# A change to a kernel

A Trainium2 kernel in raw Bass. Each change is traced through the code before it is run; then its result is given, and at the end why.

## The kernel

This version passes the check below. Parts that the changes do not touch are left out, as marked.

~~~python
from contextlib import ExitStack
import numpy as np
import concourse.bass as bass
from concourse import mybir
ALU = mybir.AluOpType
ACT = mybir.ActivationFunctionType
AX = mybir.AxisListType
F32, F16, BF16, I32 = mybir.dt.float32, mybir.dt.float16, mybir.dt.bfloat16, mybir.dt.int32
P = 128
WSCALE = 1024.0
KBOOST = 32.0
EPS = 1e-5
# ... lines 13 to 15 left out
class Signal:
    def __init__(self, sem, name, per):
        self.sem, self.name, self.per, self.seen = sem, name, per, {}
    def up(self, I, n=1):
        self.seen[I.id] = self.seen.get(I.id, 0) + n
        return self.sem, n
    def at(self, I, n):
# ... lines 23 to 33 stand in the diff
class PsumPlan:
    def __init__(self, pools, sections, tiles_of, outer, slow):
        slots = [s for p in pools.values() for s in p]
        self.tile, fills, frees = {}, dict.fromkeys(slots, 0), dict.fromkeys(slots, 0)
        self.per_loop = {}
        for sec in sections:
            turn = {p: {s: n - len(slots_) for n, s in enumerate(slots_)} for p, slots_ in pools.items()}
            now = 0
            open_until = dict.fromkeys(slots, -1)
            last_step = {(step[1].id, key): n for n, step in enumerate(sec.steps["PE"]) for key, _, _ in tiles_of(step)}
            f0, e0 = dict(fills), dict(frees)
            for n, step in enumerate(sec.steps["PE"]):
                for key, pool, n_free in tiles_of(step):
                    if n_free is None:
                        s = self.tile[(sec.name, step[1].id) + key][0]
                    else:
                        s = min((s for s in turn[pool] if open_until[s] <= n), key=turn[pool].get)
                        open_until[s] = last_step[(step[1].id, key)]
                    turn[pool][s] = now = now + 1
                    if key[0] in slow:
                        turn[pool][s] += slow[key[0]]
                    if n_free is None:
                        continue
                    self.tile[(sec.name, step[1].id) + key] = (s, fills[s], frees[s], n_free)
                    fills[s] += 1
                    frees[s] += n_free
            rounds = sec.loop[1] - sec.loop[0] if sec.loop else 1
            self.per_loop[sec.name] = {s: (fills[s] - f0[s], frees[s] - e0[s]) for s in slots}
            for s in slots:
                fills[s] = f0[s] + rounds * (fills[s] - f0[s])
                frees[s] = e0[s] + rounds * (frees[s] - e0[s])
        self.per_outer = {s: (fills[s], frees[s]) for s in slots}
ENGINES = ("PE", "ACT", "DVE", "POOL", "SP")
def woven(order, **streams):
    found = {}
    for engine in ENGINES:
        found[engine] = []
        for word in (order if isinstance(order, str) else order[engine]).split():
            stream, step = word.split(".")
            kind, *r = step.split(",")
            if stream in streams:
                found[engine].append((kind, streams[stream], *[int(v) for v in r]))
    return found
def joined(*parts):
    return {engine: [step for part in parts for step in part[engine]] for engine in ENGINES}
class Phase:
    def __init__(self, nc, ctx, name, counts, pools, sections, tiles_of, outer=1, slow={}):
        self.nc, self.ctx, self.name, self.counts = nc, ctx, name, counts
        self.sections, self.outer = sections, outer
        self.plan = PsumPlan(pools, sections, tiles_of, outer, slow)
        self.signals = {}
        slots = [s for p in pools.values() for s in p]
        self.full = {s: ctx.enter_context(nc.semaphore(f"{name}_full_{s}")) for s in slots}
        self.free = {s: ctx.enter_context(nc.semaphore(f"{name}_free_{s}")) for s in slots}
    def new_signal(self, name):
        s = Signal(self.ctx.enter_context(self.nc.semaphore(f"{self.name}_{name}")), name,
                   self.counts.get((self.name, name), 1))
        self.signals[name] = s
        return s
    def start_credits(self, eng):
        for s in list(self.signals.values()):
            eng.sem_inc(s.sem, 1)
        for s in list(self.full.values()) + list(self.free.values()):
            eng.sem_inc(s, 1)
    def measured(self):
        out = {}
        for n, s in self.signals.items():
            seen = set(s.seen.values())
            assert len(seen) == 1, (n, s.seen)
            out[(self.name, n)] = seen.pop()
        return out
# ... lines 105 to 109 left out
class Walk:
    def __init__(self, phase, eng, name, batches_per_outer=0):
        self.ph, self.eng, self.name, self.bpo = phase, eng, name, batches_per_outer
    def run(self, steps, layer=None):
        for sec in self.ph.sections:
            if sec.loop:
                with self.eng.Fori(sec.loop[0], sec.loop[1]) as i:
                    self.body(sec, steps, i, layer)
            else:
                self.body(sec, steps, None, layer)
    def body(self, sec, steps, i, layer):
        self.sec, self.i, self.layer = sec, i, layer
        for step in sec.steps[self.name]:
            kind, I, *args = step
# ... lines 124 to 130 stand in the diff
            steps[kind](I, *args)
    def _count(self, s, base, which):
        v = base
# ... lines 134 to 138 left out
    def is_full(self, *key):
        s, fills, _, _ = self.ph.plan.tile[(self.sec.name, self.I.id) + key]
        return At((self.ph.full[s], self._count(s, fills, 0) + 2), fills)
    def is_free(self, *key):
        s, _, frees, _ = self.ph.plan.tile[(self.sec.name, self.I.id) + key]
        return At((self.ph.free[s], self._count(s, frees, 1) + 1), frees)
    def is_drained(self, *key):
        s, _, frees, n_free = self.ph.plan.tile[(self.sec.name, self.I.id) + key]
# ... lines 147 to 162 left out
    for _ in range(3):
# ... lines 164 to 179 left out
    base = ((idx + f32(0.4 * Dh)) / f32(1.4 * Dh)).astype(np.float64)
    power = ((t - T // 2) / f32(window // 2)).astype(np.float64)
    scale = base[None, :] ** power[:, None]
    scale = np.concatenate([scale, scale], -1)
# ... lines 184 to 197 left out
def full_attention_phase(nc, counts, x, w_qkv, w_out, out, attn_res):
    B, T, D = x.shape
    NT, NC = T // P, D // P
    H = 16
    DH = D // H
# ... lines 203 to 207 left out
    HB = DH // 2
    KR = 3 * DH
    S = P // 2
    cos, sin = rope_tables(T, DH)
    cos_d = nc.inline_tensor(cos, name="rope_cos").ap()
    sin_d = nc.inline_tensor(sin, name="rope_sin").ap()
    last = B - 1
    order = {
        "PE": """T.M2,3,0,0 B.M1,0,0 B.M1,0,1 T.M2,3,0,1 T.M2,3,1,0 T.M2,3,1,1 T.MV,3,0,0 T.MV,3,0,1 B.M1,1,0 T.MV,3,1,0 T.MV,3,1,1
               T.M2,3,2,0 B.M1,1,1 B.M1,2,0 T.M2,3,2,1 B.M1,2,1 T.MV,3,2,0 T.MV,3,2,1 T.M2,3,3,0 T.M2,3,3,1 B.M1,3,0 T.MV,3,3,0
               B.M1,3,1 B.M1,4,0 A.XT B.M1,4,1 B.MM,0 T.MV,3,3,1 T.MO,3 B.M1,5,0 B.M1,5,1 A.PQ,0 T.MT A.PQ,1 B.M1,6,0 T.MP B.M2,0,0,0
               B.M2,0,0,1 B.M1,6,1 B.MV,0,0,0 B.MV,0,0,1 B.M2,0,1,0 B.M1,7,0 B.M2,0,1,1 B.M1,7,1 B.M2,0,2,0 B.M2,0,2,1 B.MV,0,1,0
               B.MV,0,1,1 B.M1,8,0 B.M2,0,3,0 B.M1,8,1 B.MM,1 B.M1,9,0 A.PV B.M1,9,1 B.M2,0,3,1 B.MV,0,2,0 B.MV,0,2,1 B.M1,10,0
# ... lines 221 to 239 left out
    def a(name, par, add, first=False):
        return Inst(name, par, add, first)
    sections = [
        Section("start", woven(order, A=a("A_0", 0, lambda i: 0, True))),
        Section("first", joined(woven(order, B=a("B_0", 0, lambda i: 0), A=a("A_1", 1, lambda i: 1)),
                                woven(order, B=a("B_1", 1, lambda i: 1), T=a("T_0", 0, lambda i: 0), A=a("A_2", 0, lambda i: 2)))),
        Section("pairs", joined(woven(order, B=a("B_even", 0, lambda i: i * 2), T=a("T_odd", 1, lambda i: i * 2 - 1),
                                      A=a("A_odd", 1, lambda i: i * 2 + 1)),
# ... lines 248 to 254 left out
    pools = {"pair": ["p0", "p1", "p2"], "acc": ["o0", "o1"]}
# ... lines 256 to 269 left out
    with ExitStack() as ctx:
        def sb(name, shape, dt):
            return ctx.enter_context(nc.sbuf_tensor("m_" + name, shape, dt))
        ph = Phase(nc, ctx, "m", counts, pools, sections, tiles_of)
        psum = {s: ctx.enter_context(nc.psum_tensor("m_" + s, [P, 1024], F32)) for s in pools["pair"]}
        psum |= {s: ctx.enter_context(nc.psum_tensor("m_" + s, [P, 512], F32)) for s in pools["acc"]}
        wq_h, wq_l = sb("wq_h", [P, NC, 3 * D], F16), sb("wq_l", [P, NC, 3 * D], F16)
        wo_h, wo_l = sb("wo_h", [P, NC, D], F16), sb("wo_l", [P, NC, D], F16)
        cos_t, sin_t = sb("cos", [P, T], F32), sb("sin", [P, 2, T], F32)
# ... lines 279 to 286 left out
        hi, lo = [[sb(f"{n}{r}", [P, 2, T], F16) for r in range(2)] for n in ("hi", "lo")]
        QT, KT = [[sb(f"{n}{p}", [P, NP2, T], F16) for p in range(2)] for n in ("QT", "KT")]
# ... lines 289 to 291 left out
        OT = [sb(f"OT{r}", [P, T], F32) for r in range(2)]
# ... lines 293 to 304 left out
        hi_ready, lo_ready, stacked = ph.new_signal("hi_ready"), ph.new_signal("lo_ready"), ph.new_signal("stacked")
# ... lines 306 to 309 left out
        w_hi, const_done = [ctx.enter_context(nc.semaphore("m_" + n)) for n in ("w_hi", "const_done")]
        sp_held = ctx.enter_context(nc.semaphore("m_sp_held"))
        ones_done = ctx.enter_context(nc.semaphore("m_ones_done"))
        w_lo, ident_done = [ctx.enter_context(nc.semaphore("m_" + n)) for n in ("w_lo", "ident_done")]
# ... lines 314 to 499 left out
                dve.tensor_tensor(xT_l[:].rearrange("p c t -> p (c t)"), psum[w.slot("XT")][:, :],
                                  xT_h[:].rearrange("p c t -> p (c t)"), ALU.subtract)\
# ... lines 502 to 615 left out
def layers_phase(nc, counts, wqkv, q_scale, k_scale, wo, ln_g, ln_b, w1, b1, w2, b2, out, attn_res):
    B, T, D = out.shape
    L = wqkv.shape[0]
    NT, NC = T // P, D // P
    W = P
    INNER = wo.shape[1]
    H = 8
    DH = INNER // H
    NP_ = H // 2
    HID = w2.shape[1]
    NF = -(-HID // P)
    TAIL = HID - (NF - 1) * P
    NK = 2 * (NT - 1) * W + W
    G32 = 32
    HALF = P // 2
# ... lines 631 to 639 stand in the diff
               C.OT,0 C.PV,3 N.XH C.OT,1 C.WO,0 C.WO,1 C.WO,2 C.WO,3""",
        "ACT": """C.V,0 C.V,1 C.V,2 C.V,3 A.XT C.ST,0 A.QK,0 C.ST,1 A.QK,1 C.ST,2 A.QK,2 C.ST,3 A.QK,3 F.W1,0 F.W1,1 F.H1,0 F.W1,2
               F.H1,1 F.W1,3 F.H1,2 F.W1,4 F.H1,3 F.W1,5 C.LM F.H1,4 F.H1,5 A.HI,0 C.L2,0 C.L2,1 C.L2,2 C.L2,3 C.OT,0 A.HI,1 N.XH
               C.OT,1 A.HI,2 A.HI,3""",
        "DVE": """A.XT A.QK,0 A.QK,1 A.QK,2 A.QK,3 F.W1,0 F.W1,1 C.L1,0 C.L1,1 F.W1,2 C.L1,2 C.L1,3 C.LM A.RN F.W1,3 F.W1,4 F.W1,5
               F.W2,0 N.LN F.W2,1 F.W2,2 A.SH,0 C.PV,0 C.PV,1 C.PV,2 C.OT,0 C.PV,3 N.XH C.OT,1 C.WO,0 C.WO,1 C.WO,2 C.WO,3 A.SH,1
               A.SH,2 N.ZB A.SH,3""",
        "POOL": """A.QK,0 A.QK,1 A.QK,2 A.QK,3 F.H1,0 F.H1,1 F.H1,2 A.NM,0 F.H1,3 F.H1,4 F.H1,5 A.SQ,0 C.L2,0 C.L2,1 A.NM,1 C.L2,2 C.L2,3
# ... lines 648 to 671 stand in the diff
            "ST": lambda: [(("STa", *r), "pair", 1), (("STb", *r), "pair", 1)],
            "L1": lambda: [(("L1", 2 * r[0] + e), "pair", 1) for e in range(2)],
            "LM": lambda: [(("LM",), "pair", 1)],
# ... lines 675 to 679 left out
            "W1": lambda: [(("W1", *r), "pair", 1)],
            "W2": lambda: [(("W2",), "pair", 1 if r[0] == 0 else None)],
        }.get(kind, lambda: [])()
# ... lines 683 to 689 stand in the diff
        w1_h, w1_l = sb("w1_h", [P, NC, 2 * HID], F16), sb("w1_l", [P, NC, 2 * HID], F16)
        w2_h, w2_l = sb("w2_h", [P, NF, D], F16), sb("w2_l", [P, NF, D], F16)
# ... lines 692 to 703 stand in the diff
        klt = [sb(f"klt{t}", [P, INNER], F16) for t in range(NT)]
        qkt = sb("qkt", [P, 2 * H + NP_, T], F16)
        QT, KH, KL = qkt[:, 0:H], qkt[:, H:2 * H], qkt[:, 2 * H:]
        vl = sb("vl", [P, NT, H, DH + 1], F32)
        negm, negm4, mT = sb("negm", [P, NT, H], BF16), sb("negm4", [P, NT, P // G32, G32], BF16), sb("mT", [P, T], BF16)
        Pall = sb("Pl", [P, 4, NK], F32)
        Pl = [Pall[:, r, :] for r in range(4)]
        rden, on = sb("rden", [P, NP_, 2, NT], F32), sb("on", [P, NT, INNER], F32)
        oT_h, oT_l = sb("oT_h", [P, NP_, T], F16), sb("oT_l", [P, NP_, T], F16)
        x1, x1s, xb = sb("x1", [P, NT, D], F32), sb("x1s", [P, NT, D // 2], F32), sb("xb", [P, NT, D], F32)
        stats, mv = sb("stats", [P, NT, 2, 6], F32), sb("mv", [P, NT, 2], F32)
# ... lines 715 to 733 stand in the diff
        negm_ready = S("negm_ready")
        rn_ready, vl_ready = S("rn_ready"), S("vl_ready")
        x1_ready, shifted, ar_loaded, xb_ready, z_ready = S("x1_ready"), S("shifted"), S("ar_loaded"), S("xb_ready"), S("z_ready")
        ln_link, xh_ready, xhT_h_ready = S("ln_link"), S("xh_ready"), S("xhT_h_ready")
        g_ready, hh_ready, hl_ready, y_stored = S("g_ready"), S("hh_ready"), S("hl_ready"), S("y_stored")
        q_lo_ready, hs_ready, masked = S("q_lo_ready"), S("hs_ready"), S("masked")
        xT_ready, xhT_ready, xr_loaded = S("xT_ready"), S("xhT_ready"), S("xr_loaded")
        sp_held = ctx.enter_context(nc.semaphore("f_sp_held"))
        const_done, mask_zero, mask_done = [ctx.enter_context(nc.semaphore("f_" + n)) for n in ("const_done", "mask_zero", "mask_done")]
# ... lines 743 to 745 left out
        block = ctx.enter_context(nc.Block())
        def q_hi(r):
# ... lines 748 to 769 stand in the diff
                        for c in range(NC):
# ... lines 771 to 778 stand in the diff
                for c in range(NC):
                    for t in range(NT):
# ... lines 781 to 783 left out
            def xt(I):
                to_columns("XT", xs, x_loaded.at(I, 16))
            def qk(I, t):
                pe.wait_ge(*xT_ready.at(I, 1))
                pe.wait_ge(*w.is_free("QK", t))
# ... lines 789 to 814 left out
                tiles = [psum[w.slot("L1", 2 * hp + e)] for e in range(2)]
# ... lines 816 to 894 left out
            def w1_(I, f):
                pe.wait_ge(*xhT_ready.at(I, 1))
                pe.wait_ge(*w.is_free("W1", f))
# ... lines 898 to 902 left out
                mm.then_inc(*w.fills("W1", f))
            def w2_(I, part):
                if part == 0:
                    pe.wait_ge(*w.is_free("W2"))
                pe.wait_ge(*hl_ready.at(I, NF * (part + 1) // 3))
# ... lines 908 to 932 stand in the diff
                act.activation(xT_h[:, :, 1:T + 1], psum[w.slot("XT")][:, :].rearrange("p (c t) -> p c t", c=NC), ACT.Copy)\
                    .then_inc(*xT_h_ready.up(I))
            def qk(I, t):
                act.wait_ge(*w.is_full("QK", t))
                if t > 0:
                    act.wait_ge(*ss_ready.at(I, t))
                act.activation(sq[:], psum[w.slot("QK", t)][:, :], ACT.Square).then_inc(*sq_ready.up(I))
            def v_(I, t):
                act.wait_ge(*w.is_full("V", t))
                act.activation(vl[:, t, :, 0:DH], psum[w.slot("V", t)][:, 0:INNER].rearrange("p (h d) -> p h d", h=H), ACT.Copy,
                               scale=1 / WSCALE).then_inc(*w.frees("V", t))
                if t == NT - 1:
                    act.wait_ge(*w.is_drained("V", t))
                    act.activation(mark_a[:], mark_a[:], ACT.Copy).then_inc(*vl_ready.up(I))
# ... lines 947 to 971 left out
            def ot(I, half):
                act.wait_ge(*w.is_full("OT", half))
                act.activation(oT_h[:, 2 * half:2 * half + 2, :].rearrange("p c t -> p (c t)"), psum[w.slot("OT", half)][:, :], ACT.Copy)\
                    .then_inc(*oT_h_ready.up(I))
            def xh_(I):
                act.wait_ge(*w.is_full("XH"))
                act.activation(xhT_h[:].rearrange("p c t -> p (c t)"), psum[w.slot("XH")][:, :], ACT.Copy).then_inc(*xhT_h_ready.up(I))
            def w1_(I, f):
                n = rows(f)
                act.wait_ge(*w.is_full("W1", f))
                act.activation(G[f % 2][0:n, :], psum[w.slot("W1", f)][0:n, T:2 * T], ACT.Gelu, bias=bias[0:n, 1, f:f + 1],
                               scale=1 / WSCALE).then_inc(*g_ready.up(I))
            def h1(I, f):
                n = rows(f)
                act.wait_ge(*w.is_drained("W1", f))
# ... lines 987 to 998 stand in the diff
            dve.memset(x1s[:].rearrange("p t d -> p (t d)"), 0.0).then_inc(const_done, 1)
            for m in (xT_h, xT_l):
                dve.memset(m[:, :, 0:2], 0.0)
            for m in (hT_h, hT_l, w2_h, w2_l):
                dve.memset(m[:, NF - 1, :], 0.0)
            dve.memset(mark_a[:], 0.0)
# ... lines 1005 to 1030 stand in the diff
                dve.tensor_tensor(bias[0:TAIL, :, NF - 1], wb[0:TAIL, :, NF - 1], b1_t[0:TAIL, :, NF - 1], ALU.add)\
# ... lines 1032 to 1044 stand in the diff
                                  xT_h[:, :, 1:T + 1], ALU.subtract).then_inc(*w.frees("XT"))
                dve.memset(mark_x[:], 0.0).then_inc(*xT_ready.up(I))
            def qk(I, t):
                ps = psum[w.slot("QK", t)]
                dve.wait_ge(*sq_ready.at(I, t + 1))
                dve.tensor_reduce(ss[:, t, :], sq[:].rearrange("p (h d) -> p h d", d=DH), AX.X, ALU.add).then_inc(*ss_ready.up(I))
                if t == 0:
                    dve.wait_ge(*q_lo_ready.before(I, 1))
# ... lines 1053 to 1082 left out
                    dve.tensor_reduce(negm[:, :, h], psum[w.slot("L1", h)][:, :].rearrange("p (n k) -> p n k", n=NT),
                                      AX.X, ALU.max, negate=True).then_inc(*w.frees("L1", h))
# ... lines 1085 to 1095 left out
            def ot(I, half):
                dve.wait_ge(*oT_h_ready.at(I, half + 1))
                dve.tensor_tensor(oT_l[:, 2 * half:2 * half + 2, :].rearrange("p c t -> p (c t)"), psum[w.slot("OT", half)][:, :],
                                  oT_h[:, 2 * half:2 * half + 2, :].rearrange("p c t -> p (c t)"), ALU.subtract)\
                    .then_inc(*w.frees("OT", half))
            def wo_(I, c):
                if c < NP_ - 1:
                    return
                dve.wait_ge(*w.is_full("WO"))
                dve.wait_ge(*xr_loaded.at(I, 16))
                dve.wait_ge(*shifted.before(I, 1))
                dve.wait_ge(*xb_ready.before(I, 1))
                dve.scalar_tensor_tensor(x1[:].rearrange("p t d -> p (t d)"), psum[w.slot("WO")][:, :], 1 / WSCALE,
# ... lines 1109 to 1123 stand in the diff
                    ins = dve.bn_stats(stats[:, t, 1, :], x1s[:, t, :])
                link(ins)
                dve.memset(mark_v[:], 0.0)
                for t in range(NT):
                    ins = dve.bn_aggr(mv[:, t, :], stats[:, t].rearrange("p a s -> p (a s)"))
# ... lines 1129 to 1131 left out
                for t in range(NT):
                    for i, src in enumerate((x1[:, t, 0:D // 2], x1s[:, t, :])):
                        ins = dve.tensor_scalar(xh[:, t, i * (D // 2):(i + 1) * (D // 2)], src, mv[:, t, 0:1], rstd[:, t:t + 1],
                                                ALU.subtract, ALU.mult)
                ins.then_inc(*xh_ready.up(I))
            def xh_(I):
                dve.wait_ge(*xhT_h_ready.at(I, 1))
                dve.tensor_tensor(xhT_l[:].rearrange("p c t -> p (c t)"), psum[w.slot("XH")][:, :],
                                  xhT_h[:].rearrange("p c t -> p (c t)"), ALU.subtract).then_inc(*w.frees("XH"))
                dve.memset(mark_h[:], 0.0).then_inc(*xhT_ready.up(I))
            def w1_(I, f):
# ... lines 1143 to 1146 left out
                dve.scalar_tensor_tensor(hp_[f % 2][0:n, :], psum[w.slot("W1", f)][0:n, 0:T], bias[0:n, 0, f:f + 1],
                                         G[f % 2][0:n, :], ALU.add, ALU.mult).then_inc(*w.frees("W1", f))
            def w2_(I, part):
# ... lines 1150 to 1164 stand in the diff
            pool.wait_ge(mask_zero, len(mats))
            for m in (ident, identb, identf):
                pool.affine_select(out=m[:], in_=m[:], compare_op=ALU.not_equal, fill=1.0, base=0,
# ... lines 1168 to 1187 left out
            def sq_(I, t):
                pool.wait_ge(*hi_ready.at(I, t + 1))
                pool.tensor_tensor(q_lo(t), u[t][:, 0:INNER].rearrange("p (c e d) -> p c e d", c=NP_, e=2),
                                   q_hi(t), ALU.subtract).then_inc(*q_lo_ready.up(I))
            def h1(I, f):
                n = rows(f)
                pool.wait_ge(*hs_ready.at(I, f + 1))
                pool.tensor_tensor(hT_l[0:n, f, :], hp_[f % 2][0:n, :], hT_h[0:n, f, :], ALU.subtract).then_inc(*hl_ready.up(I))
            def l2(I, hp):
                for h in (2 * hp, 2 * hp + 1):
                    pool.wait_ge(*w.is_drained("L2", h))
                    pool.tensor_tensor(mark_l[:, h:h + 1], mark_p[:], mark_p[:], ALU.add)
                    own = Pl[h % 4][:].rearrange("p (j k) -> p j k", k=W)[:, 0:2 * NT - 1:2, :]
                    nxt = Pl[h % 4][:].rearrange("p (j k) -> p j k", k=W)[:, 1:2 * NT - 1:2, :]
                    pool.affine_select(out=own, in_=own, compare_op=ALU.is_ge, fill=0.0, base=0,
                                       pattern=[[0, NT], [1, W]], channel_multiplier=-1).then_inc(*masked.up(I))
# ... lines 1204 to 1248 stand in the diff
                sp.dma_start(xr[:], out_v[I.local]).then_inc(*xr_loaded.up(I, 16))
            def lx(I):
                hold(x1_ready.at(I, 1))
                hold(xh_ready.before(I, 1))
# ... lines 1253 to 1258 stand in the diff
                if part < 2:
# ... lines 1260 to 1267 stand in the diff
    return ph.measured()
def program(nc, counts, x, w_qkv, w_out, wqkv, q_scale, k_scale, wo, ln_g, ln_b, w1, b1, w2, b2, out):
    attn_res = nc.dram_tensor("attn_res", x.shape, F32, kind="Internal").ap()
# ... lines 1271 to 1275 left out
def _head_halves(n, heads=16):
    at = np.arange(n).reshape(3, -1)
    of = at[:2].reshape(2, heads // 2, 2, 2, -1).transpose(0, 3, 2, 4, 1)
# ... lines 1279 to 1290 left out
    _, counts = build({})
    nc, _ = build(counts)
    r = run_bass_kernel_spmd(nc, [{"in_" + n: arrays[n] for n in _INS}], core_ids=[0])
    return r.results[0]["out"]
~~~

## The check

Each version is built for the chip and then run in the instruction-level simulator with its race detector on. The run must end, and the outputs must be finite and agree with the reference within bounds. A version can fail by a data race, a semaphore race, a deadlock, NaN or inf, wrong values, a read of memory that it has not written, or a refusal by the build. The simulator fills memory that was never written with NaN and refuses most reads of bytes that still belong to an earlier tile.

## Change 1, to the kernel above

~~~diff
--- before.py
+++ after.py
@@ -23,11 +23,13 @@
         return self.sem, I.b * self.per + (n + 1)
     def now(self, I):
         return self.at(I, self.seen[I.id])
+    def local(self, I, n):
+        return self.sem, I.local * self.per + (n + 1)
     def before(self, I, k):
         return self.sem, (I.b - (k - 1)) * self.per + 1
 class Inst:
-    def __init__(self, id, par, add, first=False):
-        self.id, self.par, self.add, self.first, self.b = id, par, add, first, None
+    def __init__(self, id, par, add, first=False, base=0):
+        self.id, self.par, self.add, self.first, self.base, self.b = id, par, add, first, base, None
 class Section:
     def __init__(self, name, steps, loop=None):
         self.name, self.steps, self.loop = name, steps, loop
@@ -124,7 +126,7 @@
             if kind not in steps:
                 continue
             I.b = I.add(i)
-            I.local = I.b
+            I.local = I.b - I.base if I.base else I.b
             if layer is not None:
                 I.b = I.b + layer * self.bpo
             self.I = I
@@ -631,9 +633,6 @@
     base_cos, base_sin = xpos_tables(T, DH, W, 8.0)
     cos_d = nc.inline_tensor(base_cos, name="xpos_cos").ap()
     sin_d = nc.inline_tensor(base_sin, name="xpos_sin").ap()
-    last_only = np.zeros((L, 1), np.float32)
-    last_only[L - 1] = 1.0
-    last_only_d = nc.inline_tensor(last_only, name="last_only").ap()
     order = {
         "PE": """C.V,0 C.V,1 C.V,2 C.V,3 A.XT C.ST,0 A.QK,0 C.ST,1 A.QK,1 C.ST,2 A.QK,2 C.ST,3 A.QK,3 F.W1,0 F.W1,1 C.L1,0 C.L1,1
                F.W1,2 C.L1,2 C.L1,3 F.W1,3 F.W1,4 F.W1,5 C.LM F.W2,0 C.L2,0 F.W2,1 F.W2,2 C.L2,1 C.PV,0 C.L2,2 C.L2,3 C.PV,1 C.PV,2
@@ -648,24 +647,52 @@
                N.LS A.SQ,1 A.NM,2 A.SQ,2 A.NM,3 A.SQ,3""",
         "SP": """F.W2,0 A.XT N.LX F.W2,1 F.W2,2 C.XR N.XH""",
     }
-    a = lambda n, add: Inst(n, 0, add)
-    prep = a("prep", lambda i: 0)
-    sections = [
-        Section("weights", {engine: [("WB", prep)] for engine in ENGINES}),
-        Section("first", woven(order, A=a("A_first", lambda i: 0))),
-        Section("second", woven(order, A=a("A_second", lambda i: 1), C=a("C_second", lambda i: 0))),
-        Section("third", woven(order, A=a("A_third", lambda i: 2), C=a("C_third", lambda i: 1), N=a("N_third", lambda i: 0))),
-        Section("rounds", woven(order, A=a("A", lambda i: i), C=a("C", lambda i: i - 1), N=a("N", lambda i: i - 2),
-                                F=a("F", lambda i: i - 3)), loop=(3, B)),
-        Section("last", joined(woven(order, C=a("C_last", lambda i: B - 1), N=a("N_late", lambda i: B - 2), F=a("F_later", lambda i: B - 3)),
-                               woven(order, N=a("N_last", lambda i: B - 1), F=a("F_late", lambda i: B - 2)),
-                               woven(order, F=a("F_last", lambda i: B - 1)))),
-    ]
+    def of(name, layer, add):
+        return Inst(f"{name}{layer}", 0, add, base=layer * B)
+    def weave(name, **late):
+        at, layer = name
+        return woven(order, **{x: of(f"{x}_{at}_", (layer if n >= 0 else layer - 1), (lambda i, n=n: layer * B + n)) for x, n in late.items()})
+    def with_steps(steps, engine, where, *new):
+        old = steps[engine]
+        at = {"start": 0, "end": len(old)}.get(where)
+        if at is None:
+            at = 1 + max(n for n, step in enumerate(old) if step[0] == where)
+        steps[engine] = old[:at] + list(new) + old[at:]
+    K = [Inst(f"K{layer}", 0, (lambda i, layer=layer: layer)) for layer in range(L)]
+    sections = [Section("queries", {engine: [("WQ", K[0])] for engine in ENGINES})]
+    for layer in range(L):
+        more = layer > 0
+        r0 = weave(("first", layer), A=0, **(dict(N=-1, F=-2) if more else {}))
+        r1 = weave(("second", layer), A=1, C=0, **(dict(F=-1) if more else {}))
+        r2 = weave(("third", layer), A=2, C=1, N=0)
+        if not more:
+            for engine in ("ACT", "DVE"):
+                with_steps(r0, engine, "start", ("WO_", K[0]))
+        with_steps(r0, "PE", "end", ("WO_", K[layer]))
+        with_steps(r1, "SP", "end", ("WE", K[layer]))
+        with_steps(r2, "SP", "start", ("WF", K[layer]))
+        for engine in ("PE", "ACT", "DVE"):
+            with_steps(r2, engine, "LM", ("WF", K[layer]))
+        with_steps(r2, "PE", "end", ("WR", K[layer]))
+        sections += [Section(f"first{layer}", r0), Section(f"second{layer}", r1), Section(f"third{layer}", r2)]
+        v = layer * B
+        sections.append(Section(f"rounds{layer}", woven(order, A=of("A", layer, lambda i: i), C=of("C", layer, lambda i: i - 1),
+                                                        N=of("N", layer, lambda i: i - 2), F=of("F", layer, lambda i: i - 3)),
+                                loop=(v + 3, v + B)))
+        tail = weave(("tail", layer), C=B - 1, N=B - 2, F=B - 3)
+        if layer < L - 1:
+            with_steps(tail, "SP", "start", ("WQ", K[layer + 1]))
+            for engine, where in (("ACT", "LM"), ("DVE", "W1")):
+                with_steps(tail, engine, where, ("WQ", K[layer + 1]))
+                with_steps(tail, engine, "end", ("WO_", K[layer + 1]))
+            with_steps(tail, "PE", "end", ("WQ", K[layer + 1]))
+        sections.append(Section(f"tail{layer}", tail))
+    sections += [Section("late", weave(("late", L - 1), N=B - 1, F=B - 2)), Section("last", weave(("last", L - 1), F=B - 1))]
     pools = {"pair": ["p0", "p1", "p2", "p3"]}
     def tiles_of(step):
         kind, I, *r = step
         return {
-            "WB": lambda: [(("WB",), "pair", 1)],
+            "WF": lambda: [(("WB",), "pair", 1)],
             "XT": lambda: [(("XT",), "pair", 1)],
             "QK": lambda: [(("QK", *r), "pair", 1)],
             "V": lambda: [(("V", *r), "pair", 1)],
@@ -683,7 +710,7 @@
     with ExitStack() as ctx:
         def sb(name, shape, dt):
             return ctx.enter_context(nc.sbuf_tensor("f_" + name, shape, dt))
-        ph = Phase(nc, ctx, "f", counts, pools, sections, tiles_of, outer=L, slow={"QK": 2.5})
+        ph = Phase(nc, ctx, "f", counts, pools, sections, tiles_of, slow={"QK": 2.5})
         psum = {s: ctx.enter_context(nc.psum_tensor("f_" + s, [P, 1024], F32)) for s in pools["pair"]}
         wq_h, wq_l = sb("wq_h", [P, NC, 3 * INNER], F16), sb("wq_l", [P, NC, 3 * INNER], F16)
         wo_h, wo_l = sb("wo_h", [P, NP_, D], F16), sb("wo_l", [P, NP_, D], F16)
@@ -692,12 +719,12 @@
         cos_t, sin_t = sb("cos", [P, NT, 2, DH], F32), sb("sin", [P, NT, 2, DH], F32)
         qk_scale, lng, lnb = sb("qk_scale", [P, 2, DH], F32), sb("lng", [P, NC], F32), sb("lnb", [P, NC], F32)
         b1_t, bias, b2_t = sb("b1", [P, 2, NF], F32), sb("bias", [P, 2, NF], F32), sb("b2", [P, D], F32)
-        is_last = sb("is_last", [P, 1], F32)
         ident, identb, identf = sb("ident", [P, P], F16), sb("identb", [P, P], BF16), sb("identf", [P, P], F32)
         masks, mask0, sel = sb("masks", [P, 2, P], BF16), sb("mask0", [P, 2, P], BF16), sb("sel", [P, H, P], BF16)
         xs = sb("xs", [P, NT, D], F32)
         xT_h, xT_l = sb("xT_h", [P, NC, T + 2], F16), sb("xT_l", [P, NC, T + 2], F16)
-        u = [sb(f"u{t}", [P, 2 * INNER], F32) for t in range(NT)]
+        U = sb("u", [P, NT, 2 * INNER], F32)
+        u = [U[:, t, :] for t in range(NT)]
         bt, sq = sb("bt", [P, 2 * INNER], F32), sb("sq", [P, 2 * INNER], F32)
         ss, rn, rt = [sb(n, [P, NT, 2 * H], F32) for n in ("ss", "rn", "rt")]
         qst, khh = [[sb(f"{n}{t}", [P, H, 2 * DH], F16) for t in range(NT)] for n in ("qst", "khh")]
@@ -715,19 +742,22 @@
         var, rstd, tmp = sb("var", [P, NT], F32), sb("rstd", [P, NT], F32), sb("tmp", [P, NT], F32)
         xh = sb("xh", [P, NT, D], F32)
         xhT_h, xhT_l = sb("xhT_h", [P, NC, T], F16), sb("xhT_l", [P, NC, T], F16)
-        G, hp_ = [[sb(f"{n}{r}", [P, T], F32) for r in range(2)] for n in ("G", "hp")]
-        hT_h, hT_l = sb("hT_h", [P, NF, T], F16), sb("hT_l", [P, NF, T], F16)
+        gates, hT = sb("gates", [P, 4, T], F32), sb("hT", [P, 2, NF, T], F16)
+        G, hp_ = [[gates[:, 2 * n + r, :] for r in range(2)] for n in range(2)]
+        hT_h, hT_l = hT[:, 0], hT[:, 1]
         ar, xr = xh, sb("xr", [P, NT, D], F32)
         mark_v, mark_p = sb("mark_v", [1, 1], F32), sb("mark_p", [1, 1], F32)
         mark_l, mark_a = sb("mark_l", [1, H], F32), sb("mark_a", [1, 1], F32)
         mark_x, mark_h = sb("mark_x", [1, 1], F32), sb("mark_h", [1, 1], F32)
-        st_q = qkt[:].rearrange("p h t -> p (h t)").bitcast(F32)[:, 0:NC * 3 * INNER].rearrange("p (c n) -> p c n", c=NC)
-        st_1 = Pall[:].rearrange("p r k -> p (r k)")[:, 0:NC * 2 * HID].rearrange("p (c n) -> p c n", c=NC)
-        st_2 = hT_h[:].rearrange("p f t -> p (f t)").bitcast(F32).rearrange("p (f n) -> p f n", f=NF)
-        st_o = u[0][:].rearrange("p (f n) -> p f n", f=NP_)
+        st_q = U[:, 0:NT - 1, :].rearrange("p t n -> p (t n)").rearrange("p (c n) -> p c n", c=NC)
+        st_o = u[NT - 1].rearrange("p (f n) -> p f n", f=NP_)
+        st_1 = hT[:].rearrange("p a f t -> p (a f t)").bitcast(F32)[:, 0:NC * 2 * HID].rearrange("p (c n) -> p c n", c=NC)
+        st_2 = gates[:].rearrange("p a t -> p (a t)")[:, 0:NF * D].rearrange("p (f n) -> p f n", f=NF)
         S = ph.new_signal
         wq_loaded, w1_loaded, wo_loaded, tables_loaded = S("wq_loaded"), S("w1_loaded"), S("wo_loaded"), S("tables_loaded")
-        w_hi, w_lo, w1_scaled, tables_done = S("w_hi"), S("w_lo"), S("w1_scaled"), S("tables_done")
+        w_hi, w_lo, w1_scaled = S("w_hi"), S("w_lo"), S("w1_scaled")
+        tables_done = S("tables_done")
+        w2_loaded, b2_loaded = S("w2_loaded"), S("b2_loaded")
         x_loaded, xT_h_ready, sq_ready, rn_link = S("x_loaded"), S("xT_h_ready"), S("sq_ready"), S("rn_link")
         bt_used, u_ready, hi_ready, ss_ready, stack_ready = S("bt_used"), S("u_ready"), S("hi_ready"), S("ss_ready"), S("stack_ready")
         rden_ready, oT_h_ready = S("rden_ready"), S("oT_h_ready")
@@ -748,22 +778,27 @@
             return qst[r][:].rearrange("p h (s d) -> p (h s) d", s=2).rearrange("p (c x) d -> p c x d", x=4)[:, :, 0::3, :]
         def q_lo(r):
             return qst[r][:].rearrange("p h (s d) -> p (h s) d", s=2).rearrange("p (c x) d -> p c x d", x=4)[:, :, 1:3, :]
-        def layer_inst(layer):
+        def all_of_layer(layer):
             I = Inst("layer", 0, None)
-            I.b = layer
+            I.b = layer * B
             return I
+        def weights_of(I):
+            return K[I.base // B]
         def rows(f):
             return P if f < NF - 1 else TAIL
         def hidden(g, f):
             return slice(g * HID + f * P, g * HID + f * P + rows(f))
         @block.tensor
         def _(pe):
-            w = Walk(ph, pe, "PE", B)
+            w = Walk(ph, pe, "PE")
             pe.wait_ge(const_done, N_CONST)
             pe.wait_ge(mask_done, N_MASK)
-            def weight_bias(I):
-                K = layer_inst(w.layer)
-                pe.wait_ge(*w1_loaded.at(K, w1_loaded.per))
+            def wq(I):
+                pe.wait_ge(*w_lo.at(I, 1))
+            def wo_weights(I):
+                pe.wait_ge(*w_lo.at(I, 2))
+            def wf(I):
+                pe.wait_ge(*w1_loaded.at(I, w1_loaded.per))
                 pe.wait_ge(*w.is_free("WB"))
                 for g in range(2):
                     for f in range(NF):
@@ -771,8 +806,8 @@
                             mm = pe.matmul(psum[w.slot("WB")][0:rows(f), g * NF + f:g * NF + f + 1],
                                            st_1[:, c, hidden(g, f)], lnb[:, c:c + 1], start=(c == 0), stop=(c == NC - 1))
                 mm.then_inc(*w.fills("WB"))
-                pe.wait_ge(*w_lo.at(K, 4))
-                pe.wait_ge(*tables_done.at(K, 4))
+            def wr(I):
+                pe.wait_ge(*w_lo.at(I, 4))
             def to_columns(key, src, ready):
                 pe.wait_ge(*ready)
                 pe.wait_ge(*w.is_free(key))
@@ -908,25 +943,26 @@
                 mm = to_rows("W2", range(NT), range(NF * part // 3, NF * (part + 1) // 3), NF, (hT_h, hT_l), w2_h, w2_l)
                 if part == 2:
                     mm.then_inc(*w.fills("W2"))
-            with pe.Fori(0, L) as layer:
-                w.run({"WB": weight_bias, "XT": xt, "QK": qk, "V": v_, "ST": st, "L1": l1, "LM": lm, "L2": l2, "PV": pv,
-                       "OT": ot, "WO": wo_, "XH": xh_, "W1": w1_, "W2": w2_}, layer)
+            w.run({"WQ": wq, "WO_": wo_weights, "WF": wf, "WR": wr, "XT": xt, "QK": qk, "V": v_, "ST": st, "L1": l1, "LM": lm, "L2": l2,
+                   "PV": pv, "OT": ot, "WO": wo_, "XH": xh_, "W1": w1_, "W2": w2_})
         @block.scalar
         def _(act):
-            w = Walk(ph, act, "ACT", B)
+            w = Walk(ph, act, "ACT")
             act.wait_ge(const_done, N_CONST)
-            def weight_hi(I):
-                K = layer_inst(w.layer)
-                act.wait_ge(*wq_loaded.at(K, wq_loaded.per))
-                act.activation(wq_h[:], st_q, ACT.Copy, scale=WSCALE).then_inc(*w_hi.up(K))
-                act.wait_ge(*wo_loaded.at(K, wo_loaded.per))
-                act.activation(wo_h[:], st_o, ACT.Copy, scale=WSCALE).then_inc(*w_hi.up(K))
+            def wq(I):
+                act.wait_ge(*wq_loaded.at(I, wq_loaded.per))
+                act.activation(wq_h[:], st_q, ACT.Copy, scale=WSCALE).then_inc(*w_hi.up(I))
+            def wo_weights(I):
+                act.wait_ge(*wo_loaded.at(I, wo_loaded.per))
+                if I.b > 0:
+                    act.wait_ge(*x1_ready.at(all_of_layer(I.b), 0))
+                act.activation(wo_h[:], st_o, ACT.Copy, scale=WSCALE).then_inc(*w_hi.up(I))
+            def wf(I):
+                act.wait_ge(*w2_loaded.at(I, w2_loaded.per))
                 act.activation(w2_h[:, 0:NF - 1, :], st_2[:, 0:NF - 1, :], ACT.Copy, scale=WSCALE)
-                act.activation(w2_h[0:TAIL, NF - 1, :], st_2[0:TAIL, NF - 1, :], ACT.Copy, scale=WSCALE).then_inc(*w_hi.up(K))
-                act.wait_ge(*w1_scaled.at(K, NC))
-                act.activation(w1_h[:], st_1, ACT.Copy).then_inc(*w_hi.up(K))
-                act.wait_ge(*w_lo.at(K, 4))
-                act.wait_ge(*tables_done.at(K, 4))
+                act.activation(w2_h[0:TAIL, NF - 1, :], st_2[0:TAIL, NF - 1, :], ACT.Copy, scale=WSCALE).then_inc(*w_hi.up(I))
+                act.wait_ge(*w1_scaled.at(I, NC))
+                act.activation(w1_h[:], st_1, ACT.Copy).then_inc(*w_hi.up(I))
             def xt(I):
                 act.wait_ge(*vl_ready.before(I, 1))
                 act.wait_ge(*w.is_full("XT"))
@@ -987,12 +1023,11 @@
                 act.activation(hT_h[0:n, f, :], hp_[f % 2][0:n, :], ACT.Copy, scale=1 / WSCALE).then_inc(*hh_ready.up(I))
                 act.wait_ge(*hh_ready.now(I))
                 act.activation(hp_[f % 2][0:n, :], hp_[f % 2][0:n, :], ACT.Copy, scale=1 / WSCALE).then_inc(*hs_ready.up(I))
-            with act.Fori(0, L) as layer:
-                w.run({"WB": weight_hi, "XT": xt, "QK": qk, "V": v_, "HI": hi, "ST": st, "LM": lm, "L2": l2, "OT": ot,
-                       "XH": xh_, "W1": w1_, "H1": h1}, layer)
+            w.run({"WQ": wq, "WO_": wo_weights, "WF": wf, "XT": xt, "QK": qk, "V": v_, "HI": hi, "ST": st, "LM": lm, "L2": l2, "OT": ot,
+                   "XH": xh_, "W1": w1_, "H1": h1})
         @block.vector
         def _(dve):
-            w = Walk(ph, dve, "DVE", B)
+            w = Walk(ph, dve, "DVE")
             dve.memset(mT[:], 0.0).then_inc(const_done, 1)
             dve.memset(negm4[:].rearrange("p t g h -> p (t g h)"), 0.0).then_inc(const_done, 1)
             dve.memset(vl[:, :, :, DH:DH + 1].rearrange("p t h o -> p (t h) o"), 1.0).then_inc(const_done, 1)
@@ -1005,26 +1040,29 @@
             dve.memset(mark_v[:], 0.0).then_inc(const_done, 1)
             dve.wait_ge(const_done, N_CONST - 2)
             dve.memset(mark_v[:], 0.0).then_inc(const_done, 2)
-            def weights(I):
-                K = layer_inst(w.layer)
-                dve.wait_ge(*w_hi.at(K, 1))
-                dve.scalar_tensor_tensor(wq_l[:], st_q, WSCALE, wq_h[:], ALU.mult, ALU.subtract).then_inc(*w_lo.up(K))
-                dve.wait_ge(*w_hi.at(K, 2))
-                dve.scalar_tensor_tensor(wo_l[:], st_o, WSCALE, wo_h[:], ALU.mult, ALU.subtract).then_inc(*w_lo.up(K))
-                dve.wait_ge(*w_hi.at(K, 3))
+            def wq(I):
+                dve.wait_ge(*w_hi.at(I, 1))
+                dve.scalar_tensor_tensor(wq_l[:], st_q, WSCALE, wq_h[:], ALU.mult, ALU.subtract).then_inc(*w_lo.up(I))
+                dve.wait_ge(*tables_loaded.at(I, tables_loaded.per))
+                for i in range(2):
+                    dve.tensor_tensor(cos_t[:, :, i, :], cos_t[:, :, i, :],
+                                      qk_scale[:, i:i + 1, :].to_broadcast([P, NT, DH]), ALU.mult)
+                    ins = dve.tensor_tensor(sin_t[:, :, i, :].rearrange("p t (s d) -> p t s d", s=2),
+                                            sin_t[:, :, i, :].rearrange("p t (s d) -> p t s d", s=2),
+                                            qk_scale[:, i, :].rearrange("p (s d) -> p s d", s=2)[:, ::-1, :].unsqueeze(1)
+                                            .to_broadcast([P, NT, 2, DH // 2]), ALU.mult)
+                ins.then_inc(*tables_done.up(I))
+                dve.wait_ge(*tables_done.now(I))
+            def wo_weights(I):
+                dve.wait_ge(*w_hi.at(I, 2))
+                dve.scalar_tensor_tensor(wo_l[:], st_o, WSCALE, wo_h[:], ALU.mult, ALU.subtract).then_inc(*w_lo.up(I))
+            def wf(I):
+                dve.wait_ge(*w_hi.at(I, 3))
                 dve.scalar_tensor_tensor(w2_l[:, 0:NF - 1, :], st_2[:, 0:NF - 1, :], WSCALE, w2_h[:, 0:NF - 1, :],
                                          ALU.mult, ALU.subtract)
                 dve.scalar_tensor_tensor(w2_l[0:TAIL, NF - 1, :], st_2[0:TAIL, NF - 1, :], WSCALE, w2_h[0:TAIL, NF - 1, :],
-                                         ALU.mult, ALU.subtract).then_inc(*w_lo.up(K))
-                dve.wait_ge(*tables_loaded.at(K, tables_loaded.per))
-                for i in range(2):
-                    dve.tensor_tensor(cos_t[:, :, i, :], cos_t[:, :, i, :],
-                                      qk_scale[:, i:i + 1, :].to_broadcast([P, NT, DH]), ALU.mult).then_inc(*tables_done.up(K))
-                    dve.tensor_tensor(sin_t[:, :, i, :].rearrange("p t (s d) -> p t s d", s=2),
-                                      sin_t[:, :, i, :].rearrange("p t (s d) -> p t s d", s=2),
-                                      qk_scale[:, i, :].rearrange("p (s d) -> p s d", s=2)[:, ::-1, :].unsqueeze(1)
-                                      .to_broadcast([P, NT, 2, DH // 2]), ALU.mult).then_inc(*tables_done.up(K))
-                dve.wait_ge(*w1_loaded.at(K, w1_loaded.per))
+                                         ALU.mult, ALU.subtract).then_inc(*w_lo.up(I))
+                dve.wait_ge(*w1_loaded.at(I, w1_loaded.per))
                 dve.wait_ge(*w.is_full("WB"))
                 wb = psum[w.slot("WB")][:, 0:2 * NF].rearrange("p (g f) -> p g f", g=2)
                 dve.tensor_tensor(bias[:, :, 0:NF - 1], wb[:, :, 0:NF - 1], b1_t[:, :, 0:NF - 1], ALU.add)
@@ -1032,13 +1070,14 @@
                     .then_inc(*w.frees("WB"))
                 for c in range(NC):
                     dve.tensor_scalar(st_1[:, c, :], st_1[:, c, :], lng[:, c:c + 1], WSCALE, ALU.mult, ALU.mult)\
-                        .then_inc(*w1_scaled.up(K))
-                dve.wait_ge(*w1_scaled.at(K, NC))
+                        .then_inc(*w1_scaled.up(I))
+                dve.wait_ge(*w1_scaled.at(I, NC))
                 dve.tensor_scalar(bias[:, 0, 0:NF - 1], bias[:, 0, 0:NF - 1], WSCALE, None, ALU.mult)
                 dve.tensor_scalar(bias[0:TAIL, 0, NF - 1:NF], bias[0:TAIL, 0, NF - 1:NF], WSCALE, None, ALU.mult)
-                dve.wait_ge(*w_hi.at(K, 4))
-                dve.tensor_tensor(w1_l[:], st_1, w1_h[:], ALU.subtract).then_inc(*w_lo.up(K))
-                dve.wait_ge(*w_lo.at(K, 4))
+                dve.wait_ge(*w_hi.at(I, 4))
+                dve.tensor_tensor(w1_l[:], st_1, w1_h[:], ALU.subtract).then_inc(*w_lo.up(I))
+                dve.wait_ge(*w_lo.at(I, 4))
+                dve.memset(hT_h[:, NF - 1, :], 0.0)
             def xt(I):
                 dve.wait_ge(*xT_h_ready.at(I, 1))
                 dve.tensor_tensor(xT_l[:, :, 1:T + 1], psum[w.slot("XT")][:, :].rearrange("p (c t) -> p c t", c=NC),
@@ -1109,15 +1148,18 @@
                                          xr[:].rearrange("p t d -> p (t d)"), ALU.mult, ALU.add).then_inc(*w.frees("WO"))
                 dve.memset(mark_v[:], 0.0).then_inc(*x1_ready.up(I))
             def zb(I):
+                if I.base < (L - 1) * B:
+                    return
                 dve.wait_ge(*xb_ready.at(I, 1))
-                dve.wait_ge(*ar_loaded.at(I, 16))
-                dve.scalar_tensor_tensor(xb[:].rearrange("p t d -> p (t d)"), ar[:].rearrange("p t d -> p (t d)"), is_last[:, 0:1],
-                                         xb[:].rearrange("p t d -> p (t d)"), ALU.mult, ALU.add).then_inc(*z_ready.up(I))
+                dve.wait_ge(*ar_loaded.local(I, 16))
+                dve.tensor_tensor(xb[:].rearrange("p t d -> p (t d)"), ar[:].rearrange("p t d -> p (t d)"),
+                                  xb[:].rearrange("p t d -> p (t d)"), ALU.add).then_inc(*z_ready.up(I))
             def ln(I):
                 def link(ins):
                     ins.then_inc(*ln_link.up(I))
                     dve.wait_ge(*ln_link.now(I))
-                dve.wait_ge(*z_ready.before(I, 1))
+                if I.base == (L - 1) * B:
+                    dve.wait_ge(*z_ready.local(I, 0))
                 dve.wait_ge(*shifted.at(I, 32))
                 for t in range(NT):
                     dve.bn_stats(stats[:, t, 0, :], x1[:, t, 0:D // 2])
@@ -1150,15 +1192,17 @@
                 if part < 2:
                     return
                 dve.wait_ge(*w.is_full("W2"))
-                dve.wait_ge(*z_ready.at(I, 1))
+                if I.base == (L - 1) * B:
+                    dve.wait_ge(*z_ready.local(I, 1))
+                else:
+                    dve.wait_ge(*xb_ready.at(I, 1))
                 dve.scalar_tensor_tensor(xb[:].rearrange("p t d -> p (t d)"), psum[w.slot("W2")][:, :], 1 / WSCALE,
                                          xb[:].rearrange("p t d -> p (t d)"), ALU.mult, ALU.add).then_inc(*w.frees("W2"))
-            with dve.Fori(0, L) as layer:
-                w.run({"WB": weights, "XT": xt, "QK": qk, "RN": rn_, "SH": sh, "L1": l1, "LM": lm, "PV": pv, "OT": ot, "WO": wo_,
-                       "LN": ln, "ZB": zb, "XH": xh_, "W1": w1_, "W2": w2_}, layer)
+            w.run({"WQ": wq, "WO_": wo_weights, "WF": wf, "XT": xt, "QK": qk, "RN": rn_, "SH": sh, "L1": l1, "LM": lm, "PV": pv, "OT": ot,
+                   "WO": wo_, "LN": ln, "ZB": zb, "XH": xh_, "W1": w1_, "W2": w2_})
         @block.gpsimd
         def _(pool):
-            w = Walk(ph, pool, "POOL", B)
+            w = Walk(ph, pool, "POOL")
             mats = (ident, identb, identf, sel, masks, mask0)
             for m in mats:
                 pool.memset(m[:], 0.0).then_inc(mask_zero, 1)
@@ -1204,45 +1248,51 @@
                     pool.affine_select(out=nxt, in_=nxt, compare_op=ALU.is_ge, fill=0.0, base=0,
                                        pattern=[[0, NT - 1], [-1, W]], channel_multiplier=1).then_inc(*masked.up(I))
             def ls(I):
+                pool.wait_ge(*b2_loaded.at(weights_of(I), 16))
                 pool.wait_ge(*x1_ready.at(I, 1))
                 pool.wait_ge(*y_stored.at(I, 0))
                 pool.tensor_tensor(xb[:], x1[:], b2_t[:].unsqueeze(1).to_broadcast([P, NT, D]), ALU.add).then_inc(*xb_ready.up(I))
-            with pool.Fori(0, L) as layer:
-                w.run({"QK": qk, "NM": nm, "SQ": sq_, "H1": h1, "L2": l2, "LS": ls}, layer)
+            w.run({"QK": qk, "NM": nm, "SQ": sq_, "H1": h1, "L2": l2, "LS": ls})
         @block.sync
         def _(sp):
             hold = lambda at: stop(sp, at, sp_held)
-            w = Walk(ph, sp, "SP", B)
+            w = Walk(ph, sp, "SP")
             ph.start_credits(sp)
-            def weights(I):
-                K = layer_inst(w.layer)
-                layer = w.layer
-                done = Inst("layer_before", 0, None)
-                done.b = layer * B
-                hold(y_stored.at(done, 0))
+            def load(I, done, dst, src):
+                sp.dma_start(dst, src, allow_slow_non_contiguous=True).then_inc(*done.up(I, 16))
+            def wq(I):
+                layer = I.b
+                if layer > 0:
+                    hold(hi_ready.at(all_of_layer(layer), 0))
+                    hold(q_lo_ready.at(all_of_layer(layer), 0))
+                    hold(stack_ready.at(all_of_layer(layer), 0))
                 sp.wait_ge(const_done, N_CONST)
-                def load(done, dst, src):
-                    sp.dma_start(dst, src, allow_slow_non_contiguous=True).then_inc(*done.up(K, 16))
-                load(wq_loaded, st_q, wqkv[layer].rearrange("(c p) n -> p c n", p=P))
+                load(I, wq_loaded, st_q, wqkv[layer].rearrange("(c p) n -> p c n", p=P))
+                load(I, tables_loaded, cos_t[:], cos_d.rearrange("(t p) i d -> p t i d", p=P))
+                load(I, tables_loaded, sin_t[:], sin_d.rearrange("(t p) i d -> p t i d", p=P))
+                load(I, tables_loaded, qk_scale[:, 0, :], q_scale[layer].partition_broadcast(P))
+                load(I, tables_loaded, qk_scale[:, 1, :], k_scale[layer].partition_broadcast(P))
+                load(I, wo_loaded, st_o, wo[layer].rearrange("(c p) n -> p c n", p=P))
+            def we(I):
+                hold(xb_ready.at(all_of_layer(I.b), 0))
+                load(I, b2_loaded, b2_t[:], b2[I.b].partition_broadcast(P))
+            def wf(I):
+                layer = I.b
+                hold(y_stored.at(all_of_layer(layer), 0))
                 for c in range(NC):
-                    load(w1_loaded, st_1[:, c, :], w1[layer][c * P:(c + 1) * P, :])
-                load(w1_loaded, lnb[:], ln_b[layer].rearrange("(c p) -> p c", p=P))
-                load(w1_loaded, lng[:], ln_g[layer].rearrange("(c p) -> p c", p=P))
+                    load(I, w1_loaded, st_1[:, c, :], w1[layer][c * P:(c + 1) * P, :])
+                load(I, w1_loaded, lnb[:], ln_b[layer].rearrange("(c p) -> p c", p=P))
+                load(I, w1_loaded, lng[:], ln_g[layer].rearrange("(c p) -> p c", p=P))
                 for g in range(2):
-                    load(w1_loaded, b1_t[:, g, 0:NF - 1], b1[layer][g * HID:g * HID + (NF - 1) * P].rearrange("(f p) -> p f", p=P))
-                    load(w1_loaded, b1_t[0:TAIL, g, NF - 1:NF],
+                    load(I, w1_loaded, b1_t[:, g, 0:NF - 1], b1[layer][g * HID:g * HID + (NF - 1) * P].rearrange("(f p) -> p f", p=P))
+                    load(I, w1_loaded, b1_t[0:TAIL, g, NF - 1:NF],
                          b1[layer][g * HID + (NF - 1) * P:(g + 1) * HID].rearrange("(p o) -> p o", o=1))
-                load(wo_loaded, st_o, wo[layer].rearrange("(c p) n -> p c n", p=P))
-                load(wo_loaded, st_2[:, 0:NF - 1, :], w2[layer][0:(NF - 1) * P, :].rearrange("(f p) n -> p f n", p=P))
-                load(wo_loaded, st_2[0:TAIL, NF - 1, :], w2[layer][(NF - 1) * P:HID, :])
-                load(tables_loaded, cos_t[:], cos_d.rearrange("(t p) i d -> p t i d", p=P))
-                load(tables_loaded, sin_t[:], sin_d.rearrange("(t p) i d -> p t i d", p=P))
-                load(tables_loaded, qk_scale[:, 0, :], q_scale[layer].partition_broadcast(P))
-                load(tables_loaded, qk_scale[:, 1, :], k_scale[layer].partition_broadcast(P))
-                load(tables_loaded, b2_t[:], b2[layer].partition_broadcast(P))
-                load(tables_loaded, is_last[:], last_only_d[layer].partition_broadcast(P))
+                load(I, w2_loaded, st_2[:, 0:NF - 1, :], w2[layer][0:(NF - 1) * P, :].rearrange("(f p) n -> p f n", p=P))
+                load(I, w2_loaded, st_2[0:TAIL, NF - 1, :], w2[layer][(NF - 1) * P:HID, :])
             def xt(I):
                 hold(xT_ready.before(I, 1))
+                if I.base:
+                    hold(y_stored.before(I, B))
                 sp.dma_start(xs[:], out_v[I.local]).then_inc(*x_loaded.up(I, 16))
             def xr_(I):
                 hold(x1_ready.before(I, 1))
@@ -1253,6 +1303,8 @@
                 sp.dma_start(x1s[1:P, :, :], x1[0:P - 1, :, D // 2:D]).then_inc(*shifted.up(I, 16))
                 sp.dma_start(x1s[0:1, 1:NT, :], x1[P - 1:P, 0:NT - 1, D // 2:D]).then_inc(*shifted.up(I, 16))
             def xh_(I):
+                if I.base < (L - 1) * B:
+                    return
                 hold(xhT_ready.at(I, 1))
                 sp.dma_start(ar[:], res_v[I.local]).then_inc(*ar_loaded.up(I, 16))
             def w2_(I, part):
@@ -1260,8 +1312,7 @@
                     return
                 hold(w.is_drained("W2"))
                 sp.dma_start(out_v[I.local], xb[:]).then_inc(*y_stored.up(I, 16))
-            with sp.Fori(0, L) as layer:
-                w.run({"WB": weights, "XT": xt, "XR": xr_, "LX": lx, "XH": xh_, "W2": w2_}, layer)
+            w.run({"WQ": wq, "WE": we, "WF": wf, "XT": xt, "XR": xr_, "LX": lx, "XH": xh_, "W2": w2_})
             end = Inst("after", 0, None)
             end.b = L * B
             hold(y_stored.at(end, 0))
~~~

### Trace

1. Hunks in order.
   - `Signal.local`, `Inst.base`, and `I.local = I.b - I.base`.
   - `last_only` and `is_last` go.
   - The dynamic layer loop becomes static sections per layer, with `K[layer]` weight steps WQ, WO_, WE, WF, WR.
   - Key WB moves from kind "WB" to "WF"; `outer=L` goes.
   - `U`, `gates` and `hT` become single tensors. `st_q`/`st_o` alias `U`, `st_1` aliases `hT`, `st_2` aliases `gates`.
   - New signals `w2_loaded` and `b2_loaded`.
   - PE, ACT, DVE and SP weight code is split; POOL `ls` gains a `b2_loaded` wait.
   - `zb` and the `ar` load run in the last layer only; SP `xt` gains a `y_stored` hold.

2. Shapes. The [P,1024] tiles give NC·T = 1024, NT·D = 1024 and 2·INNER = 1024, and NT = 4, so T = 512, D = 256, NC = 2, INNER = 512, NP_ = 4. The order string has W1,0 to W1,5, so NF = 6. `st_q` needs 2·1536 = 3072 words and three rows of `U` give 3·1024. `st_o` needs 4·256 = 1024, one row. `st_2` needs 6·256 = 1536 of the 2048 in `gates`. `st_1` needs 2·2·HID words; `hT` holds 2·6·512 fp16 = 3072 words, enough for HID up to 768, the most that NF = 6 allows. Storage is regrouped, not grown, and two semaphores are added.

3. Do the zero rows of hT survive staging? The short chunk of `hT_h` is words 1280 to 1535, which `st_1` covers; that of `hT_l` is words 2816 to 3071. If HID = 682, the usual two-thirds size, `st_1` ends at 2728 and misses the latter. HID is not printed. For any larger HID up to 704 it is still missed. `hT_h` is restored by `dve.memset(hT_h[:, NF - 1, :], 0.0)`, after `w_hi.at(I, 4)` (ACT has read `st_1`) and `w_lo.at(I, 4)` (DVE has read it). PE read it before `is_full("WB")`.

4. Batch numbering, taking B = 8. For layer 1, first1 gives A=8, N=7, F=6; second1 gives A=9, C=8, F=7; third1 gives A=10, C=9, N=8; rounds1 runs i = 11 to 15 with F = 8 to 12; tail1 has C=15, N=14, F=13. Each stream visits every b once, in order. `weave` assigns negative offsets to the preceding layer, so base and local agree. `n=n` binds each lambda's offset, and `layer` is a local of each `weave` call. Ids are distinct by position and layer. `measured` asserts equal counts: every K gets four `w_hi` and four `w_lo`; `ar_loaded` and `z_ready` appear only in last-layer ids.

5. Is `K[...].b` set on POOL? Walk sets it only after `if kind not in steps: continue`, and POOL handles no K kind. K objects are shared, though, and PE, ACT and DVE, defined before gpsimd, walk every K; `add` returns the constant layer, so the value left there is right. `b2_loaded.at` then waits for layer·16 + 17.

6. Staging into U. In tail0 SP holds `hi_ready`, `q_lo_ready` and `stack_ready` at b = B, so layer 0's counted readers have finished before `st_q`, cos, sin and `st_o` are overwritten. The printed `sq_` read of u belongs to `q_lo_ready`; the other users of u sit in omitted lines. Those signals belong to work queued before tail0, which does not need the new loads, so no cycle shows.

7. May ACT overwrite `wq_h` in tail0 while `C.V` for b = B-1 still reads it? ACT's order has `C.V,0` to `C.V,3` with `is_full("V", t)` before LM, and WQ is after LM. The V matmuls are therefore complete, and DVE writes `wq_l` only after `w_hi.at(I, 1)`.

8. PE no longer waits `tables_done`. DVE executes WQ before the layer's `A.XT`, ending with `dve.wait_ge(*tables_done.now(I))`; PE `qk` waits `xT_ready`, which DVE raises afterwards. QK results thus follow the tables. `A.XT` likewise follows DVE's read of `st_o`, since WO_ ends tail0 (or opens first0), and DVE's WO_ itself waits for ACT's read. U is not refilled early by A.

9. `wo_h`: ACT waits `x1_ready.at(all_of_layer(I.b), 0)`, value B + 1 for layer 1, hence all WO matmuls of layer 0. That step is at ACT's tail end; DVE's C.WO precedes its own WO_. DVE's WQ after F.W1,5 needs ACT's WQ after C.LM, whose own wait is for SP's opening load only. F.W1,5 reuses the buffer of f=3, and ACT has F.H1,3 ahead of C.LM. No loop forms.

10. FFN weights. SP's WF in third1 holds `y_stored.at` for 8 batches: 8·16 + 1 = 129, after F=7 in second1. Previous W1/W2 matmuls are then done, so `hT`, `gates`, `w1_h` and `w2_h` may be rewritten. The handshake goes ACT w2_h, DVE w2_l, PE WB, DVE scaling, ACT w1_h, DVE w1_l; PE's WR waits `w_lo` 4 before rounds1. ACT's dropped waits are covered: its Gelu waits on a W1 tile that PE makes after WR, hence after DVE's bias and `st_2` use. WB's slot: third has no F tiles, and the printed consumers of XT, V, QK, ST and L1 lie before LM+1 on ACT and DVE. `_count` is partly omitted.

11. Removing `z_ready.before` from `ln` in early layers: could DVE overwrite `xh` while PE transposes the preceding batch? DVE's own preceding N.XH waited `xhT_h_ready`, which ACT raises after `is_full("XH")`; program order then puts LN behind that PE read. In the last layer `z_ready.local(I, 0)` additionally protects the `ar` DMA data, since `ar` is `xh`. `ar_loaded.local(I, 16)` gives 17 for local 0 and 33 for local 1, matching a counter that starts there.

12. DRAM. `hold(y_stored.before(I, B))` for A=8 waits (8-7)·16+1 = 17: store 0 has landed. POOL's `y_stored.at(I, 0)` allows one store in flight, so the mixed-increment hazard the Trainium skill describes for DMAs sharing a semaphore does not arise. XR reads the same rows later on SP.

13. `b2_t`: WE holds all earlier `xb_ready`; the last LS of the old layer is in first1, ahead of WE in second1. In early layers DVE `w2_` waits `xb_ready.at(I, 1)`, so the sum in xb exists before W2 is added.

14. Weighing. No printed line gives a fault. The riskiest access is `st_q` over `U` in the tail, closed by the three SP holds together with DVE's WQ-before-A.XT order. Remaining doubt lies in omitted users of u and in PSUM slot order for the new section mixes. The forecast is a pass.

Verdict before the run: it passes the check (chance of passing: 78 in 100).

### Result

The version passed the check. It also gave the right result on a Trainium2 chip.

## Why change 1 passed

A near version deadlocked:

~~~text
DeadlockException: Deadlock detected!
simulate(): machine quiescent with 34 timeline(s) still parked — deadlock:
  core 0 I-11894: parked on SemWait { wait: SyncWait { sync_type: semaphore, id: 145, ant_name: Some("f_free_p3"), wait_mode: sem_ge_imm, wait_value: Some(169), wait_reg: None }, receive_overhead_ns: 8 }
  core 0 I-13308: parked on SemWait { wait: SyncWait { sync_type: semaphore, id: 150, ant_name: Some("f_w_hi"), wait_mode: sem_ge_imm, wait_value: Some(6), wait_reg: None }, receive_overhead_ns: 7 }
[cut]
~~~

From that version to this one:

~~~diff
--- before.py
+++ after.py
@@ -657,5 +657,5 @@
         at = {"start": 0, "end": len(old)}.get(where)
         if at is None:
-            at = 1 + [step[0] for step in old].index(where)
+            at = 1 + max(n for n, step in enumerate(old) if step[0] == where)
         steps[engine] = old[:at] + list(new) + old[at:]
     K = [Inst(f"K{layer}", 0, (lambda i, layer=layer: layer)) for layer in range(L)]
@@ -663,5 +663,5 @@
     for layer in range(L):
         more = layer > 0
-        r0 = weave(("first", layer), A=0, **(dict(C=-1) if False else {}), **(dict(N=-1, F=-2) if more else {}))
+        r0 = weave(("first", layer), A=0, **(dict(N=-1, F=-2) if more else {}))
         r1 = weave(("second", layer), A=1, C=0, **(dict(F=-1) if more else {}))
         r2 = weave(("third", layer), A=2, C=1, N=0)
@@ -683,6 +683,6 @@
         if layer < L - 1:
             with_steps(tail, "SP", "start", ("WQ", K[layer + 1]))
-            for engine in ("ACT", "DVE"):
-                with_steps(tail, engine, "LM", ("WQ", K[layer + 1]))
+            for engine, where in (("ACT", "LM"), ("DVE", "W1")):
+                with_steps(tail, engine, where, ("WQ", K[layer + 1]))
                 with_steps(tail, engine, "end", ("WO_", K[layer + 1]))
             with_steps(tail, "PE", "end", ("WQ", K[layer + 1]))
~~~

The tightest place is tail0, where ACT and DVE each take layer 1's WQ in the middle of other work. ACT's order is `F.H1,3 F.W1,5 C.LM`, with WQ placed after LM. Its `h1` begins with `act.wait_ge(*w.is_drained("W1", f))`, so ACT reaches WQ only once DVE has done F.W1,3. DVE's WQ begins with `dve.wait_ge(*w_hi.at(I, 1))`, which only ACT's WQ satisfies.

The passing version places DVE's WQ by `("DVE", "W1")` and `max(...)`, hence after F.W1,5, so F.W1,3 is already behind it.

The near version placed it after LM on both engines. DVE's order is `C.LM A.RN F.W1,3 F.W1,4 F.W1,5`, so DVE stood at WQ before F.W1,3 while ACT stood at F.H1,3. The message agrees: `f_w_hi` wait 6 is 1·4 + 1 + 1 with four increments per layer, the first raise of layer 1. The message does not say whose wait on `f_free_p3` for 169 this is: PE's `is_free` waits on such a semaphore, and ACT's `is_drained`, whose return is left out, probably does too; either would be a slot that the stopped engines have not freed.

Both edits are needed: `index` with "W1" would stop after F.W1,0, still ahead of F.W1,3 (not run). The deciding rule, that each engine takes its printed list in order and stops at a wait, comes from the code; the message shows the result.

The trace in hindsight. Step 9 decided it: it puts DVE's WQ after F.W1,5 and notes that ACT has F.H1,3 ahead of C.LM, the same edge that closed the near version's cycle, though it never names F.W1,3 as the drain needed.

Step 3 guessed HID, step 4 assumed B = 8, step 6 left other users of `U` to omitted lines, and step 10 left `_count` partly unseen. The simulator pass and the right result on a chip settle these doubts only for the configuration that was run. The numbers recount: 17 and 33 in step 11, 17 in step 12, 129 in step 10, 2728 in step 3.

To carry over. When a step that one engine's copy must signal to another is inserted into two in-order step lists, check that everything of the waiting engine's that the signalling engine waits for before its copy, directly or through another engine, stands ahead of the waiting copy; an anchor word that recurs must be resolved to its right occurrence.
